# A change to a kernel

A Trainium2 kernel in raw Bass. Each change is traced through the code before it is run; then its result is given, and at the end why.

## The inputs

From the reference program:

~~~python
kernel_name = 'mk_adaln_d2_jaxref_r4_621a87'
~~~

The reference program's inputs, by name, type and shape:

~~~text
L0_attn_x: float32 [4, 1024, 256]
L0_attn_W_in: float32 [256, 1024]
L0_attn_conv_w: float32 [512, 4]
L0_attn_conv_b: float32 [512]
L0_attn_W_x: float32 [512, 33]
L0_attn_dt_w: float32 [512]
L0_attn_dt_b: float32 [512]
L0_attn_A_log: float32 [512, 16]
L0_attn_D: float32 [512]
L0_attn_W_out: float32 [512, 256]
L0_ffn_Wr: float32 [256, 8]
L0_ffn_W1: float32 [8, 256, 384]
L0_ffn_W2: float32 [8, 384, 256]
L0_ffn_W3: float32 [8, 256, 384]
L0_c: float32 [4, 256]
L0_wmod: float32 [256, 1536]
L1_attn_Wqkv: float32 [3072, 256]
L1_attn_Wo: float32 [256, 1024]
L1_ffn_gate_w: float32 [16, 256]
L1_ffn_w1: float32 [16, 256, 512]
L1_ffn_w2: float32 [16, 512, 256]
L1_c: float32 [4, 256]
L1_wmod: float32 [256, 1536]
~~~

## The kernel

This version passes the check below. Parts that the changes do not touch are left out, as marked.

~~~python
from contextlib import ExitStack
import numpy as np
import concourse.bass as bass
from concourse import mybir
ALU = mybir.AluOpType
ACT = mybir.ActivationFunctionType
F32 = mybir.dt.float32
U32, I32 = mybir.dt.uint32, mybir.dt.int32
AX_X = mybir.AxisListType.X
P = 128
B, T, E = 4, 1024, 256
TILES = B * T // P
TPB = T // P
KE = E // P
EPS_LN = 1e-5
DI, NS, DC = 512, 16, 4
MD = DI // P
CH = 512
CPB = T // CH
CT = CH // P
# ... lines 21 to 27 stand in the diff
TILES0 = SLOTS0 // P
HEADS, DH = 8, 128
EXPERTS1, F1 = 16, 512
MF1 = F1 // P
CAP1 = int(1.25 * B * T * 2 / EXPERTS1)
# ... lines 33 to 51 left out
    count = [0]
    def link(ins):
        count[0] += 1
        ins.then_inc(sem, 1)
        eng.wait_ge(sem, count[0])
# ... lines 57 to 59 left out
        sb = lambda name, shape: ctx.enter_context(nc.sbuf_tensor(name, shape, F32))
        sem = ctx.enter_context(Semaphores(nc, "prep_"))
# ... lines 62 to 64 left out
        rows = sb("rows", [P, 2, 6, E])
# ... lines 66 to 68 left out
        c_in, wmod_in, a_in, x_in = sem("c_in"), [sem("wmod0_in"), sem("wmod1_in")], sem("a_in"), [sem(f"x{b}_in") for b in range(B)]
# ... lines 70 to 72 left out
        block = ctx.enter_context(nc.Block())
# ... lines 74 to 95 left out
        def _(pool):
            nc.gpsimd.memset(sh.zeros[:], 0.0)
            nc.gpsimd.memset(sh.ident[:], 0.0).then_inc(ident_set, 1)
            pool.wait_ge(ident_set, 1)
            nc.gpsimd.affine_select(out=sh.ident[:], in_=sh.ident[:], compare_op=ALU.not_equal, fill=1.0, base=0,
                                    pattern=[[-1, P]], channel_multiplier=1).then_inc(ident_set, 1)
        @block.scalar
        def _(act):
            act.wait_ge(c_in, 16)
            nc.scalar.activation(c_act[:], c_t[:], ACT.Silu).then_inc(c_ready, 1)
            act.wait_ge(a_in, 16)
            nc.scalar.activation(a_log[:], a_log[:], ACT.Exp).then_inc(a_exp, 1)
        @block.tensor
        def _(pe):
            pe.wait_ge(c_ready, 1)
            for l in range(2):
                pe.wait_ge(wmod_in[l], 16)
                for n in range(3):
                    for k in range(KE):
                        last = nc.tensor.matmul(mod_ps[0:B, l, n, :], c_act[:, l, k, :], wmod[:, l, k, n * 512:(n + 1) * 512],
                                                start=(k == 0), stop=(k == KE - 1))
                last.then_inc(mod_done, 1)
# ... lines 118 to 159 left out
def load_mods(sp, d, sh, layer, part, mods_in):
    sp.dma_start(sh.mods[:], d["mod_rows"][layer, 3 * part:3 * part + 3].partition_broadcast(P)).then_inc(mods_in, 16)
# ... lines 162 to 174 left out
        sb = lambda name, shape: ctx.enter_context(nc.sbuf_tensor(f"nt{layer}_{name}", shape, F32))
        sem = ctx.enter_context(Semaphores(nc, f"nt{layer}_"))
        half = sb("half", [P, 2, E])
        h_row = sb("h_row", [P, 2, E])
        h_chunk = sb("h_chunk", [P, CPB, KE, CH])
        turned = [ctx.enter_context(nc.psum_tensor(f"nt{layer}_turned{i}", [P, KE, P], F32)) for i in range(4)]
        mods_in, var_ready, std_ready, chain = sem("mods_in"), sem("var_ready"), sem("std_ready"), sem("chain")
        half_ready, row_ready, turn_done, turn_copied = sem("half_ready"), sem("row_ready"), sem("turn_done"), sem("turn_copied")
        stored = [sem(f"stored{i}") for i in range(CPB)]
        block = ctx.enter_context(nc.Block())
        @block.sync
        def _(sp):
            load_mods(sp, d, sh, layer, 0, mods_in)
            with sp.Fori(0, B) as b:
                for th in range(CPB):
                    sp.wait_ge(turn_copied, b * TPB + (th + 1) * CT + 4)
                    sp.dma_start(d["h_turned"][bass.ds(b * CPB + th, 1)].rearrange("o p k t -> (o p) k t"),
                                 h_chunk[:, th]).then_inc(stored[th], 16)
            for th in range(CPB):
                sp.wait_ge(stored[th], 16 * B + 1)
# ... lines 195 to 218 left out
        def _(dve):
            link = link_on(dve, chain)
            finish_stats(nc, dve, link, sh, var_ready, std_ready)
            dve.wait_ge(mods_in, 16)
            norm_rows(nc, dve, sh, half, h_row, half_ready, row_ready, turn_done)
def phase_mamba(nc, d, sh):
    with ExitStack() as ctx:
        sb = lambda name, shape: ctx.enter_context(nc.sbuf_tensor(name, shape, F32))
        ps = lambda name, shape: ctx.enter_context(nc.psum_tensor(name, shape, F32))
        sem = ctx.enter_context(Semaphores(nc, "ss_"))
        x_main = sb("x_main", [P, 2, DC - 1 + CH])
        tail = sb("tail", [P, MD, DC - 1])
        x_conv = sb("x_conv", [P, 2, MD, CH])
        gate = sb("gate", [P, 2, MD, CH])
        delta = sb("delta", [P, 2, MD, CH])
        u = sb("u", [P, 2, MD, CH])
        h_in = sb("h_in", [P, 2, KE, CH])
# ... lines 236 to 242 left out
        y_ps = [ps(f"y_ps{m}", [P, CH]) for m in range(MD)]
        proj_ps = [ps(f"proj_ps{i}", [P, CH]) for i in range(2)]
# ... lines 245 to 252 stand in the diff
        S = {n: sem(n) for n in names}
        bc_loaded = [sem(f"bc_loaded{i}") for i in range(RING_B)]
        h_loaded = [sem("h_loaded0"), sem("h_loaded1")]
        block = ctx.enter_context(nc.Block())
# ... lines 257 to 284 left out
                rows, n, tiles = (d["slots0"], g, 3) if g < FILL0 // 3 else (d["slots1"], g - FILL0 // 3, 2)
                first_row = c * ((FILL0 if g < FILL0 // 3 else FILL1) * P) + n * tiles * P
                part = rows[bass.ds(first_row, tiles * P), :].rearrange("(a p) e -> p a e", p=P)
                sp.dma_start(part, zeros_over(tiles)).then_inc(S["filled"], 16)
            def body(c, b, th, first, last):
                for g in range(NG):
                    load_group(c, g, first)
                    fill(c, g)
                    if g == 4 and not (last or (isinstance(c, int) and c >= B * CPB - 2)):
                        load_h(c + 2, b + 1, th, False)
                if not last:
                    store_rows(c + 1)
# ... lines 297 to 370 left out
        def _(act):
            def copy_out(c, p, m):
                act.wait_ge(S["proj_done"], c * 8 + m + 1)
                if m < MD:
                    dst = x_main[:, m % 2, DC - 1:]
                    if m >= 2 or not (isinstance(c, int) and c == 0):
# ... lines 377 to 382 stand in the diff
                nc.scalar.activation(x_conv[:, p], delta[:, p], ACT.Silu).then_inc(S["conv_act"], 1)
# ... lines 384 to 386 left out
            def copy_bc(c, first):
                act.wait_ge(S["bc_done"], c + 1)
# ... lines 389 to 400 stand in the diff
                if s == 0:
                    act.wait_ge(S["delta_ready"], c + 1)
                if not (first and s < RING_A):
                    act.wait_ge(S["summed"], c * STEPS + s + 1 - RING_A)
                for i in range(G):
                    ex = nc.scalar.activation(da[:, s % RING_A, i, :], delta[:, p, m, :], ACT.Exp,
                                              scale=sh.a_neg[:, m, g * G + i:g * G + i + 1])
                ex.then_inc(S["da_ready"], 1)
            def body(c, b, th, first, last):
                for s in range(STEPS):
# ... lines 411 to 415 left out
                    if not last:
                        if s in ACT_MAIN:
                            copy_out(c + 1, 1 - th, ACT_MAIN.index(s))
# ... lines 419 to 425 stand in the diff
                            copy_out(c + 1, 1 - th, MD + ACT_Z.index(s))
            for m in range(MD):
# ... lines 428 to 434 stand in the diff
        @block.gpsimd
        def _(pool):
            def products(c, p, s, first):
# ... lines 438 to 440 left out
                if m == 0:
                    pool.wait_ge(bc_loaded[g % RING_B], c * (32 * NG // RING_B) + 32 * (g // RING_B + 1))
                if not (first and s < RING):
# ... lines 444 to 449 stand in the diff
                    pool.wait_ge(S["z_act"], c + 1)
                nc.gpsimd.tensor_tensor(u[:, p, m, :], u[:, p, m, :], gate[:, p, m, :], ALU.mult).then_inc(S["y_gated"], 1)
            def body(c, b, th, first, last):
                for s in range(STEPS):
# ... lines 454 to 459 stand in the diff
        @block.vector
        def _(dve):
            def convolve(c, p, m, fresh):
# ... lines 463 to 465 left out
                acc, xm = delta[:, p, m, :], x_main[:, m % 2, :]
                if fresh:
                    nc.vector.memset(xm[:, 0:DC - 1], 0.0).then_inc(S["head_set"], 1)
# ... lines 469 to 494 stand in the diff
                dve.wait_ge(S["dbx_ready"], c * STEPS + s + 1)
                if th == 1:
                    dve.wait_ge(S["states_kept"], b * STEPS + s + 1)
                for i in range(G):
                    h = da[:, s % RING_A, i, :]
                    ins = nc.vector.tensor_tensor_scan(h, h, dbx[:, s % RING, i, :], 0.0 if th == 0 else state[:, s, i:i + 1],
# ... lines 501 to 518 left out
                nc.vector.tensor_tensor(gated[:, j % 2, :], out_ps[j % 2][:], sh.mods[:, 2, b, :], ALU.mult).then_inc(S["out_added"], 1)
# ... lines 520 to 523 left out
            def body(c, b, th, first, last):
                for s in range(STEPS):
                    scans(c, b, th, s)
                    outputs(c, b, th, s)
# ... lines 528 to 535 stand in the diff
                        if s < MD:
                            take_y(c - 1, 1 - th, s)
                        if DVE_OUT <= s < DVE_OUT + CT:
# ... lines 539 to 545 stand in the diff
                take_y(B * CPB - 1, 1, m)
            for j in range(CT):
                add_out(B * CPB - 1, B - 1, 1, j)
def phase_route(nc, d, sh, layer, gate_name, slots_name):
    NE = (EXPERTS0, EXPERTS1)[layer]
    with ExitStack() as ctx:
        sb = lambda name, shape, dt=F32: ctx.enter_context(nc.sbuf_tensor(f"rt{layer}_{name}", shape, dt))
        ps = lambda name, shape: ctx.enter_context(nc.psum_tensor(f"rt{layer}_{name}", shape, F32))
        sem = ctx.enter_context(Semaphores(nc, f"rt{layer}_"))
        gate_w = sb("gate_w", [P, KE, NE])
        half = sb("half", [P, 2, E])
# ... lines 557 to 572 left out
        before = sb("before", [P, NE, TILES])
        count = sb("count", [P, NE])
# ... lines 575 to 584 left out
        turned = [ps(f"turned{i}", [P, KE, P]) for i in range(2)]
# ... lines 586 to 592 left out
        block = ctx.enter_context(nc.Block())
        @block.sync
# ... lines 595 to 600 stand in the diff
            nc.gpsimd.memset(ones[:], 1.0).then_inc(pool_chain, 1)
# ... lines 602 to 651 left out
                def turn(j):
                    pe.wait_ge(row_ready, b * TPB + j + 1)
                    pe.wait_ge(turn_copied, b * TPB + j + 1)
                    for k in range(KE):
                        last = nc.tensor.transpose(turned[j % 2][:, k, :], row8[:, j, k * P:(k + 1) * P], sh.ident[:])
                    last.then_inc(row_turned, 1)
# ... lines 658 to 747 left out
def phase_experts0(nc, d, sh):
    U = 4
    with ExitStack() as ctx:
# ... lines 751 to 758 stand in the diff
        prod = sb("prod", [P, 2, H0])
        pt = sb("pt", [P, 2, MH0, P])
        ys = sb("ys", [P, U, E])
        x_ps = ps("x_ps", [P, KE, P])
        h_ps = [ps(f"h_ps{i}", [P, H0]) for i in range(2)]
# ... lines 764 to 770 stand in the diff
        LOOPS = TILES0 // U
        assert TILES0 % U == 0
        def tiles(eng, body):
# ... lines 774 to 778 left out
            for r in range(U):
                body(TILES0 - U + r, r, LOOPS - 1)
        exists = lambda j: not isinstance(j, int) or 0 <= j < TILES0
# ... lines 782 to 791 stand in the diff
                sp.dma_start(xs[:, r], d["slots0"][bass.ds(j * P, P), :]).then_inc(x_in[r], 16)
# ... lines 793 to 795 left out
            def body(j, r, q):
                if exists(j + 2):
                    load(j + 2, (r + 2) % U)
                if exists(j - 2):
                    store(j - 2, (r - 2) % U)
# ... lines 801 to 808 left out
        def _(pe):
# ... lines 810 to 841 left out
            def body(j, r, q):
                hidden(j, r)
                if exists(j - 1):
                    turn_p(j - 1, (r - 1) % U)
                if exists(j + 1):
# ... lines 847 to 853 stand in the diff
            output(TILES0 - 2, U - 2)
# ... lines 855 to 872 left out
            def body(j, r, q):
                silu(j, r)
                if exists(j + 1):
                    copy_x(j + 1, (r + 1) % U)
                if exists(j - 2):
                    copy_y(j - 2, (r - 2) % U, q - (1 if r < 2 else 0))
# ... lines 879 to 896 left out
            def body(j, r, q):
                if exists(j - 1):
                    copy_p(j - 1, (r - 1) % U)
                multiply(j, r)
            tiles(dve, body)
            copy_p(TILES0 - 1, U - 1)
def phase_experts1(nc, d, sh):
    S1 = CAP1 // P
    HALF = CAP1 // 2
    with ExitStack() as ctx:
        sb = lambda name, shape: ctx.enter_context(nc.sbuf_tensor(f"e1_{name}", shape, F32))
        ps = lambda name, shape: ctx.enter_context(nc.psum_tensor(f"e1_{name}", shape, F32))
        sem = ctx.enter_context(Semaphores(nc, "e1_"))
        w1 = sb("w1", [P, 2, KE, F1])
        w2 = sb("w2", [P, 2, MF1, E])
# ... lines 912 to 918 left out
        w1_in, w2_in, x_in, y_out = ([sem(f"{n}{i}") for i in range(2)] for n in ("w1_in", "w2_in", "x_in", "y_out"))
        x_turned, x_copied, h_done, h_act, y_done, y_copied = (sem(n) for n in "x_turned x_copied h_done h_act y_done y_copied".split())
        block = ctx.enter_context(nc.Block())
# ... lines 922 to 943 left out
            def body(e, r, q):
                sp.wait_ge(y_copied, (e + 1) * S1)
                sp.dma_start(d["outs1"][bass.ds(e * CAP1, CAP1), :].rearrange("(t p) f -> p t f", p=P), ys[:, r]).then_inc(y_out[r], 16)
                if exists(e + 2):
                    load(e + 2, r, q + 1)
# ... lines 949 to 984 left out
            def body(e, r, q):
                hidden(e, r, q)
                if exists(e + 1):
                    turn_x(e + 1, 1 - r, q + r)
                output(e, r, q)
# ... lines 990 to 993 left out
            def body(e, r, q):
                for n in range(NH):
                    m, part = n // 2, n % 2
                    act.wait_ge(h_done, e * NH + n + 1)
                    if n == 0 and not early(e, 1):
                        act.wait_ge(y_done, e * S1)
                    nc.scalar.activation(hid[:, m, part * HALF:(part + 1) * HALF], h_ps[n % 4][:], ACT.Gelu).then_inc(h_act, 1)
# ... lines 1001 to 1009 left out
            def body(e, r, q):
                if exists(e + 1):
                    copy_x(e + 1, 1 - r)
                for t in range(S1):
                    dve.wait_ge(y_done, e * S1 + t + 1)
                    if t == 0 and not early(e, 2):
                        dve.wait_ge(y_out[r], q * 16)
                    nc.vector.tensor_copy(ys[:, r, t, :], y_ps[(r + t) % 2][:]).then_inc(y_copied, 1)
            copy_x(0, 0)
            experts(dve, body)
def phase_combine(nc, d, sh, layer, outs_name):
    R = 4
    with ExitStack() as ctx:
        sb = lambda name, shape: ctx.enter_context(nc.sbuf_tensor(f"cb{layer}_{name}", shape, F32))
        sem = ctx.enter_context(Semaphores(nc, f"cb{layer}_"))
        y = sb("y", [P, R, 2, E])
        tmp = sb("tmp", [P, 2, E])
        gathered = [sem(f"gathered{r}") for r in range(R)]
        x_ready, chain = sem("x_ready"), sem("chain")
        out_stored = sem("out_stored")
        block = ctx.enter_context(nc.Block())
        @block.gpsimd
        def _(pool):
            for i in range(TILES):
                if i >= R:
                    pool.wait_ge(x_ready, i - R + 1)
                for k in range(2):
                    nc.gpsimd.indirect_dma_start(out=y[:, i % R, k, :], out_offset=None, in_=d[outs_name],
                                                 in_offset=bass.IndirectOffsetOnAxis(ap=sh.slot_of[:, k, i:i + 1], axis=0)
                                                 ).then_inc(gathered[i % R], 16)
# ... lines 1040 to 1056 left out
        if layer == 1:
            @block.sync
            def _(sp):
                out = token_tiles(d["out"])
                for b in range(B):
                    sp.wait_ge(x_ready, (b + 1) * TPB)
# ... lines 1063 to 1083 stand in the diff
        gated = sb("gated", [P, 2, E])
        s_ps = [ps(f"s_ps{i}", [P, T]) for i in range(2)]
# ... lines 1086 to 1118 stand in the diff
                        pe.wait_ge(S["v_copied"], b * 16 + n - 3)
                    for k in range(KE):
# ... lines 1121 to 1123 left out
                def project(h, i):
                    pe.wait_ge(S["qk_ready"], b * (HEADS * QK) + h * QK + i + 1)
                    for k in range(KE):
                        last = nc.tensor.matmul(qk_ps[:], w_qkv[:, k, h, i // 2, :], h_b[:, i % 2, k, :], start=(k == 0), stop=(k == KE - 1))
                    last.then_inc(S["qk_done"], 1)
# ... lines 1129 to 1139 left out
                def turn(n):
                    i = n % TPB
                    pe.wait_ge(S["normed"], b * N + n + 1)
# ... lines 1143 to 1149 stand in the diff
                    pe.wait_ge(S["copied0"], b * N + n + 2)
                    if i >= CT:
                        pe.wait_ge(S["copied1"], b * (N // 2) + h * CT + i - CT + 2)
# ... lines 1153 to 1156 left out
                def output(t):
                    if t >= 4:
                        pe.wait_ge(S["out_added"], b * TPB + t - 2)
                    for h in range(HEADS):
# ... lines 1161 to 1195 stand in the diff
                    for half in range(i // CT + 1):
                        m = min(i + 1, (half + 1) * CT) - half * CT
                        act.wait_ge(S[f"turned{half}"], (b * N + n + 1) if half == 0 else (b * (N // 2) + n // TPB * CT + i - CT + 1))
# ... lines 1199 to 1202 left out
                for n in range(2 * TPB):
                    act.wait_ge(S["v_done"], b * 16 + n + 1)
                    nc.scalar.copy(v[:, n // 2, (n % 2) * 4:(n % 2) * 4 + 4, :], bank(n)).then_inc(S["v_copied"], 1)
                for n in range(N + 2):
                    if n >= 2:
# ... lines 1208 to 1218 stand in the diff
                        dve.wait_ge(S["scored"], b * N + (h - 1) * TPB)
                    nc.vector.tensor_tensor(qk[:, h % 2, i // 2, (i % 2) * CH:(i % 2 + 1) * CH], qk_ps[:],
                                            pos[:, (i % 2) * CH:(i % 2 + 1) * CH], ALU.add).then_inc(S["qk_ready"], 1)
# ... lines 1222 to 1225 left out
                    nc.vector.tensor_tensor(diagonal, diagonal, hidden_pos[:], ALU.add).then_inc(S["masked"], 1)
# ... lines 1227 to 1229 left out
                    nc.vector.tensor_scalar(small[:, n % 4, 1:2], small[:, n % 4, 0:1], -SCALE, None, ALU.mult).then_inc(S["bias_ready"], 1)
                def normalise(n):
                    i = n % TPB
# ... lines 1233 to 1239 stand in the diff
                    dve.wait_ge(S["pv_done"], b * N + n + 2)
# ... lines 1241 to 1255 stand in the diff
                    nc.vector.tensor_tensor(gated[:, t % 2, :], bank(t)[:, 0:E], sh.mods[:, 2, b, :], ALU.mult).then_inc(S["out_added"], 1)
                    dve.wait_ge(S["out_added"], tile + 2)
# ... lines 1258 to 1263 stand in the diff
        block = ctx.enter_context(nc.Block())
        @block.sync
# ... lines 1266 to 1272 stand in the diff
        sh.x = sb("x", [P, TILES, E])
        sh.mods = sb("mods", [P, 3, B, E])
        sh.ident = sb("ident", [P, P])
        sh.zeros = sb("zeros", [P, E])
        sh.stats = sb("stats", [P, TILES, 6])
        sh.mean, sh.var, sh.rstd, sh.dif = (sb(name, [P, TILES]) for name in ("mean", "var", "rstd", "dif"))
        sh.slot_of = sb("slot_of", [P, 2, TILES], U32)
        sh.weight = sb("weight", [P, 2, TILES])
        sh.owner_i = sb("owner_i", [P, TILES0], I32)
        with ExitStack() as layer:
# ... lines 1283 to 1286 left out
            sh.w_delta = sl("w_delta", [P, MD, P])
            sh.conv_w = sl("conv_w", [P, MD, DC])
# ... lines 1289 to 1302 stand in the diff
            phase_experts1(nc, d, sh)
            phase_combine(nc, d, sh, 1, "outs1")
# ... lines 1305 to 1322 left out
    vecs = np.stack([get("L0_attn_conv_b"), get("L0_attn_dt_w"), get("L0_attn_dt_b"), get("L0_attn_D")])
# ... lines 1324 to 1336 left out
    for n, shape in _SCRATCH.items():
# ... lines 1338 to 1347 left out
~~~

## The check

Each version is built for the chip and then run in the instruction-level simulator with its race detector on. The run must end, and the outputs must be finite and agree with the reference within bounds. A version can fail by a data race, a semaphore race, a deadlock, NaN or inf, wrong values, a read of memory that it has not written, or a refusal by the build. The simulator fills memory that was never written with NaN and refuses most reads of bytes that still belong to an earlier tile.

## Change 1, to the kernel above

~~~diff
--- before.py
+++ after.py
@@ -21,7 +21,7 @@
 G = 2
 NG = NS // G
 STEPS = NG * MD
-RING, RING_A, RING_B = 4, 4, 4
+RING, RING_A, RING_B = 4, 8, 2
 EXPERTS0, H0 = 8, 384
 MH0 = H0 // P
 SLOTS0 = 2 * B * T + EXPERTS0 * P
@@ -245,8 +245,8 @@
         out_ps = [ps(f"out_ps{i}", [P, E]) for i in range(2)]
         PE_MAIN, PE_OUT, PE_BC, PE_Z = (0, 2, 4, 6), 9, 16, (19, 21, 23, 25)
         ACT_MAIN, ACT_SILU, ACT_BC, ACT_SOFT, ACT_Z = (6, 8, 10, 12), 17, 22, 24, (25, 27, 29, 31)
-        DVE_CONV, DVE_OUT, DVE_RAW, DVE_DELTA = (6, 8, 10, 12), 13, 20, 28
-        POOL_GATE = 6
+        DVE_CONV, DVE_OUT, DVE_DELTA = (6, 8, 10, 12), 13, 27
+        POOL_GATE, POOL_U = 6, 31
         names = ("proj_done proj_copied conv_chain conv_done conv_act z_act bc_done delta_done bc_copied bc_stored raw_ready "
                  "soft_chain soft_ready delta_ready u_ready da_ready dbx_ready scanned states_kept hc_ready summed "
                  "y_taken y_gated out_done out_chain out_added tail_kept head_set filled").split()
@@ -377,6 +377,9 @@
                         act.wait_ge(S["tail_kept"], (c * MD + m - 1))
                 else:
                     dst = gate[:, p, m - MD, :]
+                if m < MD:
+                    nc.scalar.activation(delta[:, p, m, :], proj_ps[m % 2][:], ACT.Identity, bias=sh.vecs[:, 0, m:m + 1],
+                                         scale=sh.conv_w[:, m, DC - 1:DC])
                 nc.scalar.copy(dst, proj_ps[m % 2][:]).then_inc(S["proj_copied"], 1)
             def silu_conv(c, p):
                 act.wait_ge(S["conv_done"], (c + 1) * MD)
@@ -389,12 +392,18 @@
                 if not first:
                     act.wait_ge(S["bc_stored"], c * 16)
                 nc.scalar.copy(bc_sb[0:2 * NS, :], proj_ps[0][0:2 * NS, :]).then_inc(S["bc_copied"], 1)
-            def softplus(c, p):
+            def softplus(c, p, first):
+                act.wait_ge(S["delta_done"], c + 1)
+                if not first:
+                    act.wait_ge(S["out_done"], (c - 1) * CT)
+                for m in range(MD):
+                    for dst, fun in ((delta, ACT.Relu), (u, ACT.Abs)):
+                        ins = nc.scalar.activation(dst[:, p, m, :], proj_ps[1][:], fun, bias=sh.vecs[:, 2, m:m + 1],
+                                                   scale=sh.vecs[:, 1, m:m + 1])
+                ins.then_inc(S["raw_ready"], 1)
                 act.wait_ge(S["raw_ready"], c + 1)
-                nc.scalar.activation(u[:, p], delta[:, p], ACT.Abs).then_inc(S["soft_chain"], 1)
-                act.wait_ge(S["soft_chain"], c * 2 + 1)
                 nc.scalar.activation(u[:, p], u[:, p], ACT.Exp, scale=-1.0).then_inc(S["soft_chain"], 1)
-                act.wait_ge(S["soft_chain"], c * 2 + 2)
+                act.wait_ge(S["soft_chain"], c + 1)
                 nc.scalar.activation(u[:, p], u[:, p], ACT.Ln, bias=1.0).then_inc(S["soft_ready"], 1)
             def decays(c, p, s, first):
                 g, m = s // MD, s % MD
@@ -419,7 +428,7 @@
                         if s == ACT_BC:
                             copy_bc(c + 1, False)
                         if s == ACT_SOFT:
-                            softplus(c + 1, 1 - th)
+                            softplus(c + 1, 1 - th, first)
                         if s in ACT_Z:
                             if s == ACT_Z[0] and not first:
                                 act.wait_ge(S["y_gated"], c * MD)
@@ -428,7 +437,7 @@
                 copy_out(0, 0, m)
             silu_conv(0, 0)
             copy_bc(0, True)
-            softplus(0, 0)
+            softplus(0, 0, True)
             for m in range(MD, 2 * MD):
                 copy_out(0, 0, m)
             chunks(act, body)
@@ -444,6 +453,9 @@
                     pool.wait_ge(S["scanned"], c * STEPS + s + 1 - RING)
                 nc.gpsimd.tensor_tensor(dbx[:, s % RING], u[:, p, m:m + 1, :].broadcast_to([P, G, CH]), b_all[:, g % RING_B],
                                         ALU.mult).then_inc(S["dbx_ready"], 1)
+            def multiply_u(c, p):
+                pool.wait_ge(S["delta_ready"], c + 1)
+                nc.gpsimd.tensor_tensor(u[:, p], delta[:, p], x_conv[:, p], ALU.mult).then_inc(S["u_ready"], 1)
             def gate_y(c, p, m):
                 pool.wait_ge(S["y_taken"], c * MD + m + 1)
                 if m == 0:
@@ -454,6 +466,9 @@
                     products(c, th, s, first)
                     if not first and POOL_GATE <= s < POOL_GATE + MD:
                         gate_y(c - 1, 1 - th, s - POOL_GATE)
+                    if not last and s == POOL_U:
+                        multiply_u(c + 1, 1 - th)
+            multiply_u(0, 0)
             chunks(pool, body)
             for m in range(MD):
                 gate_y(B * CPB - 1, 1, m)
@@ -469,26 +484,16 @@
                 else:
                     nc.vector.tensor_copy(xm[:, 0:DC - 1], tail[:, m, :]).then_inc(S["head_set"], 1)
                 dve.wait_ge(S["head_set"], c * MD + m + 1)
-                nc.vector.tensor_scalar(acc, xm[:, 0:CH], sh.conv_w[:, m, 0:1], sh.vecs[:, 0, m:m + 1],
-                                        ALU.mult, ALU.add).then_inc(S["conv_chain"], 1)
-                for j in range(1, DC):
-                    dve.wait_ge(S["conv_chain"], (c * MD + m) * (DC - 1) + j)
+                for j in range(DC - 1):
+                    if j:
+                        dve.wait_ge(S["conv_chain"], (c * MD + m) * (DC - 2) + j)
                     ins = nc.vector.scalar_tensor_tensor(out=acc, in0=xm[:, j:j + CH], scalar=sh.conv_w[:, m, j:j + 1],
                                                          in1=acc, op0=ALU.mult, op1=ALU.add)
-                    ins.then_inc(S["conv_chain"] if j < DC - 1 else S["conv_done"], 1)
+                    ins.then_inc(S["conv_chain"] if j < DC - 2 else S["conv_done"], 1)
                 nc.vector.tensor_copy(tail[:, m, :], xm[:, CH:]).then_inc(S["tail_kept"], 1)
-            def raw_delta(c, p):
-                dve.wait_ge(S["delta_done"], c + 1)
-                for m in range(MD):
-                    ins = nc.vector.tensor_scalar(delta[:, p, m, :], proj_ps[1][:], sh.vecs[:, 1, m:m + 1], sh.vecs[:, 2, m:m + 1],
-                                                  ALU.mult, ALU.add)
-                ins.then_inc(S["raw_ready"], 1)
             def finish_delta(c, p):
                 dve.wait_ge(S["soft_ready"], c + 1)
-                nc.vector.scalar_tensor_tensor(out=delta[:, p], in0=delta[:, p], scalar=0.0, in1=u[:, p],
-                                               op0=ALU.max, op1=ALU.add).then_inc(S["delta_ready"], 1)
-                dve.wait_ge(S["delta_ready"], c + 1)
-                nc.vector.tensor_tensor(u[:, p], delta[:, p], x_conv[:, p], ALU.mult).then_inc(S["u_ready"], 1)
+                nc.vector.tensor_tensor(delta[:, p], delta[:, p], u[:, p], ALU.add).then_inc(S["delta_ready"], 1)
             def scans(c, b, th, s):
                 g, m = s // MD, s % MD
                 dve.wait_ge(S["da_ready"], c * STEPS + s + 1)
@@ -528,8 +533,6 @@
                     if not last:
                         if s in DVE_CONV:
                             convolve(c + 1, 1 - th, DVE_CONV.index(s), th == CPB - 1)
-                        if s == DVE_RAW:
-                            raw_delta(c + 1, 1 - th)
                         if s == DVE_DELTA:
                             finish_delta(c + 1, 1 - th)
                     if not first:
@@ -539,7 +542,6 @@
                             add_out(c - 1, b if th == 1 else b - 1, 1 - th, s - DVE_OUT)
             for m in range(MD):
                 convolve(0, 0, m, True)
-            raw_delta(0, 0)
             finish_delta(0, 0)
             chunks(dve, body)
             for m in range(MD):
@@ -595,6 +597,11 @@
         def _(sp):
             load_mods(sp, d, sh, layer, 1, mods_in)
             sp.dma_start(gate_w[:], d[gate_name].rearrange("(k p) n -> p k n", p=P)).then_inc(gate_in, 16)
+            if layer == 0:
+                for e in range(EXPERTS0):
+                    for i, name in enumerate(("L0_ffn_W1", "L0_ffn_W3")):
+                        sp.dma_start(sh.w13[:, e, i], d[name][e].rearrange("(k p) f -> p k f", p=P)).then_inc(sh.e0_w_in, 16)
+                    sp.dma_start(sh.w2_0[:, e], d["L0_ffn_W2"][e].rearrange("(m p) f -> p m f", p=P)).then_inc(sh.e0_w_in, 16)
         @block.gpsimd
         def _(pool):
             nc.gpsimd.memset(tri[:], 1.0).then_inc(pool_chain, 1)
@@ -751,8 +758,7 @@
         sb = lambda name, shape: ctx.enter_context(nc.sbuf_tensor(f"e0_{name}", shape, F32))
         ps = lambda name, shape: ctx.enter_context(nc.psum_tensor(f"e0_{name}", shape, F32))
         sem = ctx.enter_context(Semaphores(nc, "e0_"))
-        w13 = sb("w13", [P, EXPERTS0, 2, KE, H0])
-        w2 = sb("w2", [P, EXPERTS0, MH0, E])
+        w13, w2 = sh.w13, sh.w2_0
         xs = sb("xs", [P, U, E])
         xt = sb("xt", [P, 2, KE, P])
         act_h = sb("act_h", [P, 2, H0])
@@ -764,7 +770,7 @@
         g_ps = [ps(f"g_ps{i}", [P, H0]) for i in range(2)]
         p_ps = ps("p_ps", [P, MH0, P])
         y_ps = ps("y_ps", [P, E])
-        w_in, x_in, y_out = sem("w_in"), [sem(f"x_in{i}") for i in range(U)], [sem(f"y_out{i}") for i in range(U)]
+        x_in, y_out = [sem(f"x_in{i}") for i in range(U)], [sem(f"y_out{i}") for i in range(U)]
         x_turned, x_copied, h_done, silu_done, prod_done, p_turned, p_copied, y_done, y_copied = (
             sem(n) for n in "x_turned x_copied h_done silu_done prod_done p_turned p_copied y_done y_copied".split())
         block = ctx.enter_context(nc.Block())
@@ -782,10 +788,7 @@
         early = lambda j, n: isinstance(j, int) and j < n
         @block.sync
         def _(sp):
-            for e in range(EXPERTS0):
-                for i, name in enumerate(("L0_ffn_W1", "L0_ffn_W3")):
-                    sp.dma_start(w13[:, e, i], d[name][e].rearrange("(k p) f -> p k f", p=P)).then_inc(w_in, 16)
-                sp.dma_start(w2[:, e], d["L0_ffn_W2"][e].rearrange("(m p) f -> p m f", p=P)).then_inc(w_in, 16)
+            sp.dma_start(sh.w_qkv[:], d["wqkvT"].rearrange("(k p) (h c f) -> p k h c f", p=P, h=HEADS, c=3)).then_inc(sh.att_w_in, 16)
             def load(j, r):
                 if not early(j, U):
                     sp.wait_ge(x_turned, j - U + 1)
@@ -847,7 +850,7 @@
                     turn_x(j + 1, (r + 1) % U, q + (r + 1) // U)
                 if exists(j - 2):
                     output(j - 2, (r - 2) % U)
-            pe.wait_ge(w_in, 48 * EXPERTS0)
+            pe.wait_ge(sh.e0_w_in, 48 * EXPERTS0)
             turn_x(0, 0, 0)
             tiles(pe, body)
             turn_p(TILES0 - 1, U - 1)
@@ -1063,21 +1066,27 @@
                     sp.dma_start(out[:, b * TPB:(b + 1) * TPB], sh.x[:, b * TPB:(b + 1) * TPB]).then_inc(out_stored, 16)
                 sp.wait_ge(out_stored, 16 * B)
 def phase_attention(nc, d, sh):
+    R = 2
     SCALE = float(1.0 / np.sqrt(np.float32(DH)))
     N = HEADS * TPB
+    PROJECT = (1, 3, 5, 7)
     QK = 2 * CPB
     with ExitStack() as ctx:
         sb = lambda name, shape: ctx.enter_context(nc.sbuf_tensor(f"at_{name}", shape, F32))
         ps = lambda name, shape: ctx.enter_context(nc.psum_tensor(f"at_{name}", shape, F32))
         sem = ctx.enter_context(Semaphores(nc, "at_"))
-        w_qkv = sb("w_qkv", [P, KE, HEADS, 3, DH])
+        w_qkv = sh.w_qkv
         w_o = sb("w_o", [P, HEADS, E])
         pos = sb("pos", [P, T])
+        gate0 = sb("gate0", [P, B, E])
+        y = sb("y", [P, R, 2, E])
+        tmp = sb("tmp", [P, 2, E])
+        rows = sb("rows", [P, 2, E])
         hidden_pos = sb("later", [P, P])
         h_b = sb("h_b", [P, CPB, KE, CH])
         v = sb("v", [P, TPB, HEADS, DH])
         qk = sb("qk", [P, 2, 2, T])
-        probs = sb("probs", [P, 4, T])
+        probs = sb("probs", [P, 3, T])
         pt = sb("pt", [P, 2, TPB, P])
         attn = sb("attn", [P, HEADS, T])
         small = sb("small", [P, 4, 4])
@@ -1086,33 +1095,62 @@
         pt_ps = [ps(f"pt_ps{i}", [P, CT, P]) for i in range(2)]
         o_ps = ps("o_ps", [P, P])
         qk_ps = ps("qk_ps", [P, CH])
-        names = ("w_in h_in later_set v_done v_copied qk_done qk_ready scored masked max_taken bias_ready exp_done inverted "
+        gathered = [sem(f"gathered{r}") for r in range(R)]
+        names = ("mods_in pos_in w_o_in combine_chain combined stats_in stats_chain var_ready std_ready rstd_ready half_ready row_ready row_turned "
+                 "h_copied later_set v_done v_copied qk_done qk_ready scored masked max_taken bias_ready exp_done inverted "
                  "normed turned0 turned1 copied0 copied1 pv_done attn_ready out_done out_added chain").split()
         S = {n: sem(n) for n in names}
         block = ctx.enter_context(nc.Block())
+        ADD = tuple(4 + 5 * j for j in range(TPB))
+        VAR, ROOT, INVERT = ADD[-1] + 2, ADD[-1] + 4, ADD[-1] + 6
+        NORM, TURN, COPY = N - 9, N - 7, N - 6
+        def batches(eng, body):
+            with eng.Fori(0, B - 1) as b:
+                body(b, False)
+            body(B - 1, True)
         @block.sync
         def _(sp):
-            sp.dma_start(w_qkv[:], d["wqkvT"].rearrange("(k p) (h c f) -> p k h c f", p=P, h=HEADS, c=3)).then_inc(S["w_in"], 16)
-            sp.dma_start(w_o[:], d["woT"].rearrange("(h p) e -> p h e", p=P)).then_inc(S["w_in"], 16)
-            sp.dma_start(pos[:], d["posT"]).then_inc(S["w_in"], 16)
-            with sp.Fori(0, B) as b:
-                sp.wait_ge(S["qk_done"], b * (HEADS * QK) + 1)
-                for th in range(CPB):
-                    sp.dma_start(h_b[:, th], d["h_turned"][bass.ds(b * CPB + th, 1)].rearrange("o p k t -> (o p) k t")).then_inc(S["h_in"], 16)
+            load_mods(sp, d, sh, 1, 0, S["mods_in"])
+            sp.dma_start(gate0[:], d["mod_rows"][0, 5].partition_broadcast(P)).then_inc(S["mods_in"], 16)
+            sp.dma_start(pos[:], d["posT"]).then_inc(S["pos_in"], 16)
+            sp.dma_start(w_o[:], d["woT"].rearrange("(h p) e -> p h e", p=P)).then_inc(S["w_o_in"], 16)
         @block.gpsimd
         def _(pool):
+            def fetch(i):
+                if i >= R:
+                    pool.wait_ge(S["combined"], i - R + 1)
+                for k in range(2):
+                    nc.gpsimd.indirect_dma_start(out=y[:, i % R, k, :], out_offset=None, in_=d["outs0"],
+                                                 in_offset=bass.IndirectOffsetOnAxis(ap=sh.slot_of[:, k, i:i + 1], axis=0)
+                                                 ).then_inc(gathered[i % R], 16)
+            for i in range(TPB):
+                fetch(i)
             nc.gpsimd.memset(hidden_pos[:], 0.0).then_inc(S["later_set"], 1)
             pool.wait_ge(S["later_set"], 1)
             nc.gpsimd.affine_select(out=hidden_pos[:], in_=hidden_pos[:], compare_op=ALU.is_ge, fill=-3e38, base=0,
                                     pattern=[[-1, P]], channel_multiplier=1).then_inc(S["later_set"], 1)
+            for i in range(TPB, TILES):
+                fetch(i)
         def bank(n):
             return s_ps[n // 2 % 2][:, (n % 2) * CH:(n % 2 + 1) * CH]
         @block.tensor
         def _(pe):
-            for name in ("qk_done", "qk_ready", "out_added", "pv_done", "attn_ready", "copied0", "copied1"):
+            for name in ("qk_done", "qk_ready", "out_added", "pv_done", "attn_ready", "copied0", "copied1", "h_copied"):
                 pe.sem_inc(S[name], 1)
-            pe.wait_ge(S["w_in"], 48)
-            with pe.Fori(0, B) as b:
+            pe.sem_inc(S["row_turned"], 2)
+            pe.wait_ge(sh.att_w_in, 16)
+            pe.wait_ge(S["w_o_in"], 16)
+            def turn_rows(nb, j):
+                pe.wait_ge(S["row_ready"], nb * TPB + j + 1)
+                pe.wait_ge(S["h_copied"], nb * TPB + j + 1)
+                if j == 0:
+                    pe.wait_ge(S["qk_ready"], nb * (HEADS * QK) + 1)
+                for k in range(KE):
+                    last = nc.tensor.transpose(qk_ps[:, k * P:(k + 1) * P], rows[:, j % 2, k * P:(k + 1) * P], sh.ident[:])
+                last.then_inc(S["row_turned"], 1)
+            for j in range(TPB):
+                turn_rows(0, j)
+            def batch(b, last_batch):
                 def values(n):
                     t, part = n // 2, n % 2
                     if n >= 4:
@@ -1143,7 +1181,7 @@
                     for half in range(i // CT + 1):
                         pe.wait_ge(S[f"copied{half}"], (b * N + n + 1) if half == 0 else (b * (N // 2) + n // TPB * CT + i - CT + 1))
                         for j in range(half * CT, min(i + 1, (half + 1) * CT)):
-                            last = nc.tensor.transpose(pt_ps[half][:, j % CT, :], probs[:, n % 4, j * P:(j + 1) * P], sh.ident[:])
+                            last = nc.tensor.transpose(pt_ps[half][:, j % CT, :], probs[:, n % 3, j * P:(j + 1) * P], sh.ident[:])
                         last.then_inc(S[f"turned{half}"], 1)
                 def weigh(n):
                     h, i = n // TPB, n % TPB
@@ -1161,35 +1199,51 @@
                         last = nc.tensor.matmul(bank(t)[:, 0:E], attn[:, h, t * P:(t + 1) * P], w_o[:, h, :],
                                                 start=(h == 0), stop=(h == HEADS - 1))
                     last.then_inc(S["out_done"], 1)
-                pe.wait_ge(S["h_in"], b * (16 * CPB) + 16 * CPB)
+                pe.wait_ge(S["h_copied"], b * TPB + TPB + 1)
                 pe.wait_ge(S["out_added"], b * TPB + 1)
                 for n in range(2 * TPB):
                     values(n)
                 for i in range(QK):
                     project(0, i)
                 pe.wait_ge(S["v_copied"], b * 16 + 16)
-                for n in range(N + 2):
-                    if n >= 2:
-                        turn(n - 2)
+                for n in range(N + 3):
                     if n < N:
                         score(n)
-                        if n % 2 == 1 and n // TPB + 1 < HEADS:
-                            project(n // TPB + 1, n % TPB // 2)
-                    if n >= 2:
-                        weigh(n - 2)
+                    if n < N and n % TPB in PROJECT and n // TPB + 1 < HEADS:
+                        project(n // TPB + 1, PROJECT.index(n % TPB))
+                    if 2 <= n < N + 2:
+                        turn(n - 2)
+                    if not last_batch and TURN <= n < TURN + TPB:
+                        turn_rows(b + 1, n - TURN)
+                    if n >= 3:
+                        weigh(n - 3)
                 pe.wait_ge(S["attn_ready"], b * N + N + 1)
                 for t in range(TPB):
                     output(t)
+            batches(pe, batch)
         @block.scalar
         def _(act):
-            with act.Fori(0, B) as b:
+            def root(nb):
+                act.wait_ge(S["var_ready"], nb + 1)
+                of_batch = bass.ds(nb * TPB, TPB)
+                nc.scalar.activation(sh.var[:, of_batch], sh.var[:, of_batch], ACT.Sqrt).then_inc(S["std_ready"], 1)
+            def copy_rows(nb, j):
+                act.wait_ge(S["row_turned"], nb * TPB + j + 3)
+                if j == 0:
+                    act.wait_ge(S["qk_done"], nb * (HEADS * QK) + 1)
+                nc.scalar.copy(h_b[:, j // CT, :, (j % CT) * P:(j % CT + 1) * P],
+                               qk_ps[:, 0:KE * P].rearrange("p (k t) -> p k t", k=KE)).then_inc(S["h_copied"], 1)
+            root(0)
+            for j in range(TPB):
+                copy_rows(0, j)
+            def batch(b, last_batch):
                 def exponential(n):
                     i = n % TPB
                     act.wait_ge(S["bias_ready"], b * N + n + 1)
-                    if n >= 4:
-                        act.wait_ge(S[f"turned{(n - 4) % TPB // CT}"],
-                                    (b * N + n - 3) if (n - 4) % TPB < CT else (b * (N // 2) + (n - 4) // TPB * CT + (n - 4) % TPB - CT + 1))
-                    nc.scalar.activation(probs[:, n % 4, 0:(i + 1) * P], s_ps[n % 2][:, 0:(i + 1) * P], ACT.Exp,
+                    if n >= 3:
+                        act.wait_ge(S[f"turned{(n - 3) % TPB // CT}"],
+                                    (b * N + n - 2) if (n - 3) % TPB < CT else (b * (N // 2) + (n - 3) // TPB * CT + (n - 3) % TPB - CT + 1))
+                    nc.scalar.activation(probs[:, n % 3, 0:(i + 1) * P], s_ps[n % 2][:, 0:(i + 1) * P], ACT.Exp,
                                          bias=small[:, n % 4, 1:2], scale=SCALE, accum_out=small[:, n % 4, 2:3]).then_inc(S["exp_done"], 1)
                 def copy_turned(n):
                     i = n % TPB
@@ -1208,11 +1262,68 @@
                         copy_turned(n - 2)
                     if n < N:
                         exponential(n)
+                    if not last_batch and n == ROOT:
+                        root(b + 1)
+                    if not last_batch and COPY <= n < COPY + TPB:
+                        copy_rows(b + 1, n - COPY)
+            batches(act, batch)
         @block.vector
         def _(dve):
-            dve.wait_ge(S["w_in"], 48)
+            STATS_OPS = 6
+            def combine(nb, j):
+                tile, r, t = nb * TPB + j, j % R, tmp[:, j % 2, :]
+                dve.wait_ge(gathered[r], nb * (32 * TPB // R) + 32 * (j // R + 1))
+                nc.vector.tensor_scalar(t, y[:, r, 0, :], sh.weight[:, 0, bass.ds(tile, 1)], None, ALU.mult).then_inc(S["combine_chain"], 1)
+                dve.wait_ge(S["combine_chain"], tile * 3 + 1)
+                nc.vector.scalar_tensor_tensor(out=t, in0=y[:, r, 1, :], scalar=sh.weight[:, 1, bass.ds(tile, 1)], in1=t,
+                                               op0=ALU.mult, op1=ALU.add).then_inc(S["combine_chain"], 1)
+                dve.wait_ge(S["combine_chain"], tile * 3 + 2)
+                nc.vector.tensor_tensor(t, t, gate0[:, nb, :], ALU.mult).then_inc(S["combine_chain"], 1)
+                dve.wait_ge(S["combine_chain"], tile * 3 + 3)
+                nc.vector.tensor_tensor(sh.x[:, tile, :], sh.x[:, tile, :], t, ALU.add).then_inc(S["combined"], 1)
+                dve.wait_ge(S["combined"], tile + 1)
+                nc.vector.bn_stats(sh.stats[:, tile, :], sh.x[:, tile, :]).then_inc(S["stats_in"], 1)
+            def variance(nb):
+                at = bass.ds(nb * TPB, TPB)
+                stat = lambda i: sh.stats[:, at, i]
+                mean, dif, var = sh.mean[:, at], sh.dif[:, at], sh.var[:, at]
+                count = [0]
+                def link(ins):
+                    count[0] += 1
+                    ins.then_inc(S["stats_chain"], 1)
+                    dve.wait_ge(S["stats_chain"], nb * STATS_OPS + count[0])
+                dve.wait_ge(S["stats_in"], nb * TPB + TPB)
+                link(nc.vector.tensor_tensor(mean, stat(1), stat(4), ALU.add))
+                link(nc.vector.tensor_scalar(mean, mean, 0.5, None, ALU.mult))
+                link(nc.vector.tensor_tensor(dif, stat(1), stat(4), ALU.subtract))
+                link(nc.vector.tensor_tensor(dif, dif, dif, ALU.mult))
+                link(nc.vector.tensor_tensor(var, stat(2), stat(5), ALU.add))
+                link(nc.vector.tensor_scalar(dif, dif, 0.25, EPS_LN, ALU.mult, ALU.add))
+                nc.vector.scalar_tensor_tensor(out=var, in0=var, scalar=1.0 / E, in1=dif, op0=ALU.mult, op1=ALU.add).then_inc(S["var_ready"], 1)
+            def invert(nb):
+                at = bass.ds(nb * TPB, TPB)
+                dve.wait_ge(S["std_ready"], nb + 1)
+                nc.vector.reciprocal(sh.rstd[:, at], sh.var[:, at]).then_inc(S["rstd_ready"], 1)
+            def normalise_rows(nb, j):
+                tile = nb * TPB + j
+                if j == 0:
+                    dve.wait_ge(S["rstd_ready"], nb + 1)
+                dve.wait_ge(S["row_turned"], tile + 1)
+                nc.vector.scalar_tensor_tensor(out=rows[:, j % 2, :], in0=sh.x[:, tile, :], scalar=sh.mean[:, bass.ds(tile, 1)],
+                                               in1=sh.mods[:, 1, nb, :], op0=ALU.subtract, op1=ALU.mult).then_inc(S["half_ready"], 1)
+                dve.wait_ge(S["half_ready"], tile + 1)
+                nc.vector.scalar_tensor_tensor(out=rows[:, j % 2, :], in0=rows[:, j % 2, :], scalar=sh.rstd[:, bass.ds(tile, 1)],
+                                               in1=sh.mods[:, 0, nb, :], op0=ALU.mult, op1=ALU.add).then_inc(S["row_ready"], 1)
+            dve.wait_ge(S["mods_in"], 32)
+            for j in range(TPB):
+                combine(0, j)
+            variance(0)
+            invert(0)
+            for j in range(TPB):
+                normalise_rows(0, j)
+            dve.wait_ge(S["pos_in"], 16)
             dve.wait_ge(S["later_set"], 2)
-            with dve.Fori(0, B) as b:
+            def batch(b, last_batch):
                 def add_pos(h, i):
                     dve.wait_ge(S["qk_done"], b * (HEADS * QK) + h * QK + i + 2)
                     if i == 0 and h >= 2:
@@ -1233,7 +1344,7 @@
                     dve.wait_ge(S["exp_done"], b * N + n + 1)
                     nc.vector.reciprocal(small[:, n % 4, 3:4], small[:, n % 4, 2:3]).then_inc(S["inverted"], 1)
                     dve.wait_ge(S["inverted"], b * N + n + 1)
-                    row = probs[:, n % 4, 0:(i + 1) * P]
+                    row = probs[:, n % 3, 0:(i + 1) * P]
                     nc.vector.tensor_scalar(row, row, small[:, n % 4, 3:4], None, ALU.mult).then_inc(S["normed"], 1)
                 def keep(n):
                     h, i = n // TPB, n % TPB
@@ -1241,15 +1352,24 @@
                     nc.vector.tensor_copy(attn[:, h, i * P:(i + 1) * P], o_ps[:]).then_inc(S["attn_ready"], 1)
                 for i in range(QK):
                     add_pos(0, i)
-                for n in range(N + 3):
+                for n in range(N + 4):
+                    if n >= 4:
+                        keep(n - 4)
+                    if not last_batch:
+                        if n in ADD:
+                            combine(b + 1, ADD.index(n))
+                        if n == VAR:
+                            variance(b + 1)
+                        if n == INVERT:
+                            invert(b + 1)
+                        if NORM <= n < NORM + TPB:
+                            normalise_rows(b + 1, n - NORM)
                     if n < N:
                         maximum(n)
                     if 1 <= n <= N:
                         normalise(n - 1)
-                    if n < N and n % 2 == 1 and n // TPB + 1 < HEADS:
-                        add_pos(n // TPB + 1, n % TPB // 2)
-                    if n >= 3:
-                        keep(n - 3)
+                    if n < N and n % TPB in PROJECT and n // TPB + 1 < HEADS:
+                        add_pos(n // TPB + 1, PROJECT.index(n % TPB))
                 for t in range(TPB):
                     tile = b * TPB + t
                     dve.wait_ge(S["out_done"], tile + 1)
@@ -1258,6 +1378,19 @@
                     nc.vector.tensor_tensor(sh.x[:, tile, :], sh.x[:, tile, :], gated[:, t % 2, :], ALU.add).then_inc(S["chain"], 1)
                     dve.wait_ge(S["chain"], tile + 1)
                     nc.vector.bn_stats(sh.stats[:, tile, :], sh.x[:, tile, :])
+            batches(dve, batch)
+def dev_fill(nc, d, sh):
+    with ExitStack() as ctx:
+        filled = ctx.enter_context(nc.semaphore("filled"))
+        block = ctx.enter_context(nc.Block())
+        @block.sync
+        def _(sp):
+            n = 0
+            for name, tiles, first in (("slots0", TILES0, 0), ("slots1", EXPERTS1 * CAP1 // P, 0), ("outs1", 1, EXPERTS1 * CAP1 // P)):
+                for t in range(tiles):
+                    sp.dma_start(d[name][(first + t) * P:(first + t + 1) * P], sh.zeros[:]).then_inc(filled, 16)
+                    n += 16
+            sp.wait_ge(filled, n)
 def store_x(nc, d, sh):
     with ExitStack() as ctx:
         stored = ctx.enter_context(nc.semaphore("stored"))
@@ -1266,7 +1399,7 @@
         def _(sp):
             sp.dma_start(token_tiles(d["out"]), sh.x[:]).then_inc(stored, 16)
             sp.wait_ge(stored, 16)
-def program(nc, d, stop=99):
+def program(nc, d, stop=99, start=0):
     sh = Shared()
     with ExitStack() as ctx:
         sb = lambda name, shape, dt=F32: ctx.enter_context(nc.sbuf_tensor(name, shape, dt))
@@ -1289,14 +1422,23 @@
             sh.vecs = sl("inner_vecs", [P, 4, MD])
             sh.a_neg = sl("a_neg", [P, MD, NS])
             phase_prepare(nc, d, sh)
-            phase_norm_turn(nc, d, sh, 0)
-            phase_mamba(nc, d, sh)
-        if stop >= 2:
-            phase_route(nc, d, sh, 0, "L0_ffn_Wr", "slots0")
-            phase_experts0(nc, d, sh)
-            phase_combine(nc, d, sh, 0, "outs0")
+            if start >= 1:
+                dev_fill(nc, d, sh)
+            if start < 1:
+                phase_norm_turn(nc, d, sh, 0)
+                phase_mamba(nc, d, sh)
         if stop >= 3:
-            phase_norm_turn(nc, d, sh, 1)
+          with ExitStack() as attention_weights:
+            aw = lambda name, shape: attention_weights.enter_context(nc.sbuf_tensor(name, shape, F32))
+            sh.w_qkv = aw("w_qkv", [P, KE, HEADS, 3, DH])
+            sh.att_w_in = attention_weights.enter_context(Semaphores(nc, "aw_"))("loaded")
+            with ExitStack() as expert_weights:
+                ew = lambda name, shape: expert_weights.enter_context(nc.sbuf_tensor(name, shape, F32))
+                sh.w13 = ew("w13", [P, EXPERTS0, 2, KE, H0])
+                sh.w2_0 = ew("w2_0", [P, EXPERTS0, MH0, E])
+                sh.e0_w_in = expert_weights.enter_context(Semaphores(nc, "ew_"))("loaded")
+                phase_route(nc, d, sh, 0, "L0_ffn_Wr", "slots0")
+                phase_experts0(nc, d, sh)
             phase_attention(nc, d, sh)
         if stop >= 4:
             phase_route(nc, d, sh, 1, "gate_wT", "slots1")
~~~

### Trace

1. Hunks in order.
- Rings: `RING_A` goes 4→8 and `RING_B` 4→2.
- Mamba schedule: raw delta moves from DVE to ACT (`delta`, `u`, `proj_ps[1]`, `raw_ready`). The fourth conv tap becomes an ACT Identity into `delta`. `soft_chain` now counts one per chunk, and `u = delta*x_conv` moves to Pool as `multiply_u`.
- Conv: three chained taps, `conv_chain` at `DC - 2` per m.
- Route 0 loads `sh.w13` and `sh.w2_0` on `sh.e0_w_in`. Experts0 uses them and loads `sh.w_qkv` on `sh.att_w_in`.
- Attention: combine(0) and norm_turn(1) are folded in, with new buffers `gate0, y, tmp, rows`. `probs` goes to 3 slots, weigh and keep come one step later, and row transposes share `qk_ps`.
- Program: `dev_fill` (only for `start >= 1`), the nesting of the weights, and removal of the separate combine and norm phases.

2. Rings. `da` is indexed `s % RING_A`, and `act.wait_ge(S["summed"], c * STEPS + s + 1 - RING_A)` frees step s-8. STEPS = 32 is divisible by 8. The Pool wait on `bc_loaded` is `c * 128 + 32 * (g // 2 + 1)` with NG = 8, so four groups of 32 per semaphore per chunk. The body of `load_group` is left out. `da` grows by 16 KiB; the shapes of the B and C rings are left out, so that sum cannot be formed.

3. Conv. ACT writes `delta[:, p, m, :]` with `w[DC-1]*x + bias`, then the copy increments `proj_copied`. DVE adds j = 0, 1, 2. Taps 0 and 1 increment `conv_chain`, and the waits are base+1 and base+2 with base `(c*MD+m)*2`. The third tap increments `conv_done`. The counts agree. The last readers of that delta half are ACT's own decays of chunk c-2 and Pool's `multiply_u(c-2)`, which came before the products behind `summed`.

4. Softplus. Relu and Abs of the same affine, then Exp(-|x|), Ln(1+.), and the DVE add give softplus. `softplus(c+1)` overwrites `u` of chunk c-1; `out_done >= ((c+1)-1)*CT` covers chunks 0..c-1. Exp follows a wait on `raw_ready`, and Ln follows `soft_chain >= c+1`. `multiply_u` waits for `delta_ready`, which follows DVE's read of `u`. At s = 31 Pool needs DVE's s = 27 and ACT's s = 24, both behind it, so no circle forms there.

5. Weights. There are 8 experts × 3 DMAs × 16 = 384 = `48 * EXPERTS0`. `w_qkv` is one DMA, and `pe.wait_ge(sh.att_w_in, 16)` covers it. Both allocations outlive their readers.

6. SBUF bytes per partition. The base tensors are x 32768, mods 12288, ident 512, zeros 1024, stats 768, four vectors 512, slot_of 256, weight 256, owner_i 288 = 48672. The attention tensors are w_qkv 24576, w_o 8192, pos 4096, gate0 4096, y 4096, tmp 2048, rows 2048, later 512, h_b 8192, v 32768, qk 16384, probs 12288, pt 8192, attn 32768, small 64, gated 2048 = 162368. The total is 211040. The Trainium skill's SBUF page gives 224 KiB less 16 KiB, about 208 KiB, so it fits with about 1,800 left. Experts0 needs 48672 + 24576 + 49152 + 24576 + 19456 = 166432. Attention PSUM is 4 + 2 + 1 + 1 = 8 banks.

7. Combine. Tile i uses `y` slot i%2. `gathered` reaches 128nb + 32(j//2+1), which matches two DMAs per tile. Refetch waits for `combined >= i-1`, so tile i-2 is finished. `combine_chain` gets three increments per tile. Variance has six links, matching `STATS_OPS`. The operands are legal, and `gate0` is covered by `mods_in >= 32`.

8. Row pipeline, prologue. PE seeds `row_turned` with 2 and `h_copied` with 1. DVE tile j waits for `row_turned >= j+1`, which frees its slot j%2. PE turn j waits for `h_copied >= j+1`, so copy j-1 is done. ACT copy j waits for `row_turned >= j+3`. In the prologue ACT does nothing between copies, so the pipeline flows.

9. Row pipeline inside batch 0 (nb = 1). N = 64, so NORM = 55, TURN = 57, COPY = 58. The order within a step is as follows.
- DVE: `keep(n-4)`, `normalise_rows`, then `maximum(n)`, `normalise(n-1)`, `add_pos`.
- PE: `score`, `project`, `turn(n-2)`, `turn_rows`, `weigh(n-3)`.
- ACT: `copy_turned(n-2)`, `exponential(n)`, then `copy_rows(b+1, n-COPY)`.

Does the interleaving close a circle?
- n = 55 and 56: rows 0 and 1 need `row_turned >= 9` and `>= 10`. The value is 2 + 8 = 10, so both pass.
- n = 57: row 2 needs 11, which is turn 0. PE's step 57 needs `normed` through row 55 (DVE step 56), `row_ready` of row 0, and `qk_ready >= 33`, met by the last `add_pos` at step 55. `h_copied >= 9` holds. It passes.
- n = 58: row 3 waits for `row_turned >= 8+3+1 = 12`, so turn 1 must be done.

10. Following turn 1. PE runs `turn_rows(1, 1)` at n = 58 with `pe.wait_ge(S["h_copied"], nb * TPB + j + 1)`, which is 10. The value is 1 + 8 = 9 until `copy_rows(1, 0)` runs. ACT issues that copy at n = 58, after `exponential(58)`. That waits for `bias_ready >= 0*64 + 58 + 1 = 59`, and `bias_ready` is not in the seeded list. Its 59th increment comes from `maximum(58)`, which DVE issues after `normalise_rows(1, 3)` in the same step.

11. Could one link be loose? `bias_ready` is incremented once per score row, by the line just before `def normalise`, and DVE has run rows 0 to 57, giving 58. `row_turned` stands at 2 + 8 + 1 = 11 against 12. The single `qk_ps` bank has no second copy slot, and the wait on `h_copied` is unconditional. DVE, PE and ACT each issue in queue order, so nothing later can supply the missing increment. The circle is DVE row 3 → PE turn 1 → ACT copy 0 → ACT exponential 58 → DVE maximum 58 → behind DVE row 3.

12. Remaining places. `probs` slot n%3: the exponential waits for the turn of n-3. `root` at n = 43 falls between variance at 41 and invert at 45 and closes. `h_b` is rewritten only after `qk_done >= 33`, so all of the batch's projections have read it. The next batch waits for `h_copied >= b*8+9`.

13. Weighing. No race or wrong count shows up in the mamba, route or expert parts; some lines there are hidden, and attention's space fits narrowly. The circle in steps 9 to 11 is met on every schedule in the first batch, at step 58. The forecast is that the kernel builds, runs up to attention and stops there with three engines waiting on each other.

Verdict before the run: it deadlocks (chance of passing: 4 in 100).

### Result

The version deadlocked.

~~~text
DeadlockException: Deadlock detected!
simulate(): machine quiescent with 9 timeline(s) still parked — deadlock:
  Core 0: DVE waits for PE, PE waits for ACT, ACT waits for DVE.
  The program has branches, so an instruction said to be still to come may never run.
  Core 0: DVE is stuck at I-14610 (RegisterAlu, just before kernel.py:1312): at_row_turned (Sem115) is 11 and must be >= 12. PE I-10257 (Matmult, kernel.py:1149) adds 1 on each pass of its loop, and PE is stuck in that loop at I-10279; 7 more instructions would add to it.
  Core 0: PE is stuck at I-10279 (Matmult, kernel.py:1149): at_h_copied (Sem116) is 9 and must be >= 10. ACT I-12510 (TensorCopy, kernel.py:1234) would add 1, but comes 4 instructions after I-12500, where ACT is stuck; 7 more instructions would add to it.
  Core 0: ACT is stuck at I-12500 (EventSemaphore, just before kernel.py:1246): at_bias_ready (Sem125) is 58 and must be >= 59. DVE I-13245 (TensorScalarPtr, kernel.py:1341) adds 1 on each pass of its loop, and DVE is stuck in that loop at I-14610; 127 more instructions would add to it.
  Core 0: SP is stuck at I-15815 (EventSemaphore, just after kernel.py:1116): barrier_Pool_Activation_PE_DVE_SP_release (Sem97) is 0 and must be >= 1. PL I-15818 (EventSemaphore, just before kernel.py:49) would add 4, but comes 59 instructions after I-8824, where PL is stuck; 8 more instructions would add to it.
  ... the rest is left out
~~~

## Trying a fix

Steps 10 and 11 found it: the message's `at_row_turned` 11 of 12, `at_h_copied` 9 of 10 and `at_bias_ready` 58 of 59 are that circle. `COPY = N - 6` sets it off; the first copy must come before `exponential(58)`, so `COPY` must be `N - 7`.

~~~diff
--- before.py
+++ after.py
@@ -1104,5 +1104,5 @@
         ADD = tuple(4 + 5 * j for j in range(TPB))
         VAR, ROOT, INVERT = ADD[-1] + 2, ADD[-1] + 4, ADD[-1] + 6
-        NORM, TURN, COPY = N - 9, N - 7, N - 6
+        NORM, TURN, COPY = N - 9, N - 7, N - 7
         def batches(eng, body):
             with eng.Fori(0, B - 1) as b:
~~~

Copy j now follows `exponential(57 + j)` and needs PE turn j of step 57 + j, whose printed waits reach DVE back only to step 56 + j. DVE row j at step 55 + j then needs copy j - 3 of ACT step 54 + j, behind its own `maximum(54 + j)`. No circle remains, and the eighth copy falls at step 64, inside the loop. Waits, counts and space stay as they are. The left-out `score` lines and the unrun later phases carry the risk. Chance of passing: 82 in 100.

The patched version passed the check.

The run confirms that `COPY = N - 7` breaks the circle, and that no second fault shows; the patched version was not run on a chip. The patch cures the fault and keeps the weaving. It gives up one step of slack for `copy_rows`. Both uses of "must" are too strict. By the printed lines `NORM = N - 8` would put row 3 behind `maximum(58)`, so that the first copy could stay after `exponential(58)`, and `copy_rows` before `exponential` would serve too.

## Why change 1 failed

The deciding rule comes from the code and the message: one engine's instructions issue in written order, so a wait there must not need anything behind it.

Before the change the separate `phase_norm_turn(nc, d, sh, 1)` turned the rows ahead of attention, with four `turned` tiles of its own. No score row stood between a turn and its copy.

A chip would hang as well: the Trainium skill's page on debugging hangs names unsatisfiable semaphore waits as a cause.

The trace in hindsight. The forecast was right, with the real cause. Steps 9 to 11 decided it, and they hold.

The recount gives the same 48672, 162368, 211040 and 166432 bytes, and 8 PSUM banks in attention.

The build settles step 6's narrow fit of about 1,800 bytes. The patched version's pass settles what steps 2 and 13 left open on hidden lines, as far as the check goes: the `load_group` waits and ring space, and the mamba, route and expert parts.

To carry over. When a pipeline over a shared buffer, such as `qk_ps`, is woven into another loop, write down each engine's order within one step. Then follow each wait back to the instruction that satisfies it, through everything that this instruction stands behind, and check that the chain never comes back to something behind the first wait on its own engine.
